# A change to a kernel

A Trainium2 kernel in raw Bass. Each change is traced through the code before it is run; then its result is given, and at the end why.

## The inputs

The reference program's inputs, by name, type and shape:

~~~text
x: float32 [32, 32, 128]
ctx_1024: float32 [32, 257, 128]
L0_xattn_wq: float32 [128, 128]
L0_xattn_bq: float32 [128]
L0_xattn_wk: float32 [128, 128]
L0_xattn_bk: float32 [128]
L0_xattn_wv: float32 [128, 128]
L0_xattn_bv: float32 [128]
L0_xattn_wo: float32 [128, 128]
L0_xattn_bo: float32 [128]
L0_attn_WA: float32 [128, 128]
L0_attn_WB: float32 [128, 128]
L0_attn_WAf: float32 [128, 128]
L0_attn_WBf: float32 [128, 128]
L0_attn_w1: float32 [1, 128]
L0_attn_w2: float32 [1, 128]
L0_attn_b: float32 [1]
L0_attn_Wc: float32 [1, 128]
L0_ffn_gate_kernel: float32 [128, 8]
L0_ffn_w0: float32 [8, 128, 512]
L0_ffn_w1: float32 [8, 128, 512]
L0_ffn_wo: float32 [8, 512, 128]
~~~

## The kernel

This version passes the check below. Parts that the changes do not touch are left out, as marked.

~~~python
from contextlib import ExitStack
import concourse.bass as bass
from concourse import mybir
F32 = mybir.dt.float32
F32R = mybir.dt.float32r
BF16 = mybir.dt.bfloat16
I32 = mybir.dt.int32
U32 = mybir.dt.uint32
ALU = mybir.AluOpType
ACT = mybir.ActivationFunctionType
AX = mybir.AxisListType
B, SQ, D = 32, 32, 128
SKV = 257
SKP = 258
HF = D // 2
KEYS = 256
H, HD = 16, 8
G, J = 4, 4
TOK = B * SQ
NT = TOK // 128
BPT = 128 // SQ
E, F, FC = 8, 512, 4
HALF = TOK // 2
HT = NT // 2
TOPK = 2
SLOT_TILES = (TOPK * TOK + E * 127) // 128
SLOT_BUFS = 4
TABLE_ROWS = TOPK * TOK
ROW = D + 2
EPS = 1e-5
Q_SCALE = float(HD) ** -0.5
W_Q0, W_Q1, W_K, W_V, W_O, W_B, W_BF = (slice(n * D, (n + 1) * D) for n in range(7))
V_BQ0, V_BQ1, V_BK, V_BV, V_W1, V_W2, V_B = (slice(n, n + 1) for n in range(7))
def build(nc, x, ctx_keys, ctx_last, weights, vectors, rows, gate, w01, wo, out):
    with ExitStack() as stack:
        def sb(name, shape, dt=F32):
            return stack.enter_context(nc.sbuf_tensor(name, shape, dt))
        def sem(name):
            return stack.enter_context(nc.semaphore(name))
        x_tok = sb("x_tok", [128, NT, D])
        x1_tok = sb("x1_tok", [128, NT, D])
        x2_tok = sb("x2_tok", [128, NT, D])
        w_sb = sb("w_sb", [128, 7 * D])
        vec_sb = sb("vec_sb", [128, 7])
        row_sb = sb("row_sb", [128, 1, D])
        gate_sb = sb("gate_sb", [128, E])
        last_sb = sb("last_sb", [128, B])
        last_rep = sb("last_rep", [128, B, SQ])
        ident = sb("ident", [128, 128])
        head_mask = sb("head_mask", [128, H // 2])
        expert_no = sb("expert_no", [128, E])
# ... lines 52 to 90 left out
        before = sb("before", [128, 128], BF16)
# ... lines 92 to 126 left out
        table = nc.dram_tensor("table", (TABLE_ROWS + 1, ROW), F32).ap()
        bank = [stack.enter_context(nc.psum_tensor(f"bank{n}", [128, 512], F32)) for n in range(8)]
# ... lines 129 to 133 left out
        w_in, vec_in, row_in, gate_in, last_in = (
            sem(n) for n in ("w_in", "vec_in", "row_in", "gate_in", "last_in"))
# ... lines 136 to 162 left out
        turn_gate_ready, mix_done, xf_ready, xb_ready, edges_ready, mix_turned, gamma_ready, u_x1_ready = (
            sem(n) for n in ("turn_gate_ready", "mix_done", "xf_ready", "xb_ready", "edges_ready", "mix_turned",
                             "gamma_ready", "u_x1_ready"))
# ... lines 166 to 172 left out
        def tile(t):
            return slice(t * 128, (t + 1) * 128)
        def half(n):
            return slice(n * HALF, (n + 1) * HALF)
        def half_tiles(n):
            return slice(n * HT, (n + 1) * HT)
        def half_batches(n):
            return slice(n * B // 2, (n + 1) * B // 2)
        def finish_attention(engine, own, t, between=None):
            heads = [128, t.stop - t.start, H, HD]
            att = att_tok[:, t, :].rearrange("p t (h d) -> p t h d", d=HD)
            vl = v_last[:, t, :].rearrange("p t (h d) -> p t h d", d=HD)
            own(engine.tensor_tensor(vl, vl, sum_last_tok[:, 1, t, :].unsqueeze(3).to_broadcast(heads), ALU.mult))
            own(engine.tensor_tensor(att, att, vl, ALU.add))
            if between:
                between()
            return engine.tensor_tensor(att, att, r_sum[:, t, :].unsqueeze(3).to_broadcast(heads), ALU.mult)
        def mixed(n, t):
            return bank[(6, 4)[n] + t // 2][:, (D + 1) * (t % 2):(D + 1) * (t % 2 + 1)]
        def slot_loads(s):
            return 16 * (s // SLOT_BUFS + 1)
        @block.sync
        def _(sp):
            for n in range(2):
                sp.dma_start(x_tok[:, half_tiles(n), :], x[half(n), :].rearrange("(t p) d -> p t d", p=128)
                             ).then_inc(x_in[n], 16)
            sp.dma_start(w_sb[:], weights).then_inc(w_in, 16)
            sp.dma_start(vec_sb[:], vectors).then_inc(vec_in, 16)
            sp.dma_start(last_sb[:], ctx_last).then_inc(last_in, 16)
            for k in range(BPT):
                sp.dma_start(ctx_sb[k][:], ctx_keys[:, k, :]).then_inc(ctx_in[k], 16)
            sp.dma_start(row_sb[:], rows.partition_broadcast(128)).then_inc(row_in, 16)
            sp.dma_start(gate_sb[:], gate).then_inc(gate_in, 16)
            sp.wait_ge(empty_ready, 1)
            sp.dma_start(table[TABLE_ROWS:TABLE_ROWS + 1, :], empty_row[0:1, :]).then_inc(table_stored, 16)
            sp.dma_start(w01_sb[:, 0, :, :], w01[0]).then_inc(expert_in, 16)
            sp.dma_start(wo_sb[:, 0, :, :], wo[0]).then_inc(expert_in, 16)
            with sp.Fori(1, B // BPT) as i:
                for k in range(BPT):
                    sp.wait_ge(kv_done, BPT * i + (k - BPT + 1))
                    sp.dma_start(ctx_sb[k][:], ctx_keys[:, BPT * i + k, :]).then_inc(ctx_in[k], 16)
                sp.dma_start(w01_sb[:, bass.ds(i, 1), :, :].rearrange("p e m f -> p (e m f)"),
                             w01[bass.ds(i, 1)].rearrange("e p m f -> p (e m f)")).then_inc(expert_in, 16)
                sp.dma_start(wo_sb[:, bass.ds(i, 1), :, :].rearrange("p e c d -> p (e c d)"),
                             wo[bass.ds(i, 1)].rearrange("e p c d -> p (e c d)")).then_inc(expert_in, 16)
            sp.wait_ge(x2_ready, 2)
            sp.dma_start(out.rearrange("(t p) d -> p t d", p=128), x2_tok[:]).then_inc(out_started, 16)
            for c in range(TOPK):
                if c == 1:
                    sp.wait_ge(twin_ready, 2)
                sp.wait_ge(top_w_ready, c + 1)
                sp.dma_start(table[TOK * c:TOK * (c + 1), :].rearrange("(t p) r -> p t r", p=128),
                             rows_tok[:, :, c, :]).then_inc(table_stored, 16)
            sp.wait_ge(out_done, 16 * SLOT_TILES)
        @block.gpsimd
        def _(pool):
            steps = [0]
            def own(ins):
                steps[0] += 1
                ins.then_inc(pool_step, 1)
                pool.wait_ge(pool_step, steps[0])
            def inverse_roots(nth):
                pool.wait_ge(var_ready, 2 * nth - 1)
                first = slice(0, HT)
                own(pool.tensor_tensor(rstd[:, first], var_eps[:, first], minus_half[:, first], ALU.pow))
                pool.tensor_tensor(shift[:], minus_mean[:], rstd[:, first], ALU.mult).then_inc(shift_ready, 1)
                pool.wait_ge(var_ready, 2 * nth)
                second = slice(HT, NT)
                pool.tensor_tensor(rstd[:, second], var_eps[:, second], minus_half[:, second], ALU.pow
                                   ).then_inc(rstd_ready, 1)
            own(pool.memset(minus_half[:], -0.5))
            inverse_roots(1)
            own(pool.memset(ident[:], 0.0))
            pool.affine_select(out=ident[:], in_=ident[:], compare_op=ALU.not_equal, fill=1.0, base=0,
                               pattern=[[-1, 128]], channel_multiplier=1).then_inc(consts_ready, 1)
            own(pool.memset(head_mask[:], 1.0))
# ... lines 249 to 276 left out
            pool.affine_select(out=expert_before[:], in_=expert_before[:], compare_op=ALU.is_gt, fill=0.0,
                               base=0, pattern=[[1, E], [-1, E]], channel_multiplier=0).then_inc(consts_ready, 1)
            pool.wait_ge(q_ready, 1)
            pool.wait_ge(kl_split_ready, 1)
            def batch(i, k, first=False):
                p = k % 2
                if not (first and k < 2):
                    pool.wait_ge(scores_done, G * BPT * i + G * (k - 1))
                q = q_twice[:, :, bass.ds(SQ * BPT * i + SQ * k, SQ)]
                pool.tensor_copy(q_now[p][:], q)
                pool.tensor_copy(q_parts[p][:, 0, :, :], q).then_inc(q_parts_ready, 1)
                pool.wait_ge(q_parts_ready, 2 * BPT * i + (2 * k + 1))
                pool.tensor_tensor(q_parts[p][:, 1, :, :], q_now[p][:], q_parts[p][:, 0, :, :], ALU.subtract
                                   ).then_inc(q_parts_ready, 1)
                pool.wait_ge(q_parts_ready, 2 * BPT * i + (2 * k + 2))
                shape = [128, 4, H // 2, SQ]
                pool.tensor_tensor(qbd_sb[p][:],
                                   q_parts[p][:].rearrange("p s h q -> p (s h) q").unsqueeze(2).to_broadcast(shape),
                                   head_mask[:].unsqueeze(1).unsqueeze(3).to_broadcast(shape),
                                   ALU.mult).then_inc(qbd_ready, 1)
                pool.tensor_copy(k_split[p][:, :, KEYS:SKP], k_last_split[:, :, bass.ds(BPT * i + k, 1), :]
                                 .rearrange("p h a n -> p h (a n)")).then_inc(k_last_ready, 1)
            def keep_last(i, k):
                pool.wait_ge(probs_ready, G * BPT * i + G * (k + 1))
                pool.tensor_copy(sum_last[:, 1, bass.ds(BPT * i + k, 1), :].rearrange("p a g -> p (a g)"),
                                 p_sb[k % 2][:, :, KEYS]).then_inc(last_kept, 1)
            batch(0, 0, True)
            batch(0, 1, True)
            pool.wait_ge(q_ready, 2)
            for k in range(2, BPT):
                batch(0, k, True)
                keep_last(0, k - 2)
            with pool.Fori(1, B // BPT) as i:
                for k in range(BPT):
                    batch(i, k)
                    if k < 2:
                        keep_last(i - 1, k + 2)
                    else:
                        keep_last(i, k - 2)
            pool.wait_ge(vec_in, 16)
            for m in range(2):
                pool.tensor_copy(turn_gate[m][:, 0:D], ident[:])
                pool.tensor_copy(turn_gate[m][:, D:D + 1], vec_sb[:, (V_W1, V_W2)[m]])
            pool.memset(turn_gate[2][:, D:D + 1], 0.0)
            last = pool.tensor_scalar(turn_gate[2][:, 0:D], ident[:], -1.0, None, ALU.mult)
            last.then_inc(turn_gate_ready, 1)
            pool.wait_ge(v_last_ready, 2)
            pool.wait_ge(sums_spread, 1)
            def between():
                keep_last(B // BPT - 1, 2)
                pool.wait_ge(sums_ready, 1)
            finish_attention(pool, own, slice(0, NT - 1), between).then_inc(att_ready, 1)
            keep_last(B // BPT - 1, 3)
            pool.wait_ge(row_in, 16)
            for n in range(2):
                pool.wait_ge(x_in[n], 16)
            pool.tensor_tensor(x1_tok[:], x_tok[:], row_sb[:, 0, :].unsqueeze(1).to_broadcast([128, NT, D]),
                               ALU.add).then_inc(xbo_ready, 1)
            inverse_roots(2)
            u = norm_ft[:].rearrange("p (b q) -> p b q", q=SQ)
            for n in range(2):
                b = half_batches(n)
                pool.wait_ge(norm_ft_ready[n], 2)
                pool.tensor_copy(xf_ft[:, b, 0:1], u[:, b, 0:1])
                pool.tensor_copy(xb_ft[:, b, SQ - 1:SQ], u[:, b, SQ - 1:SQ]).then_inc(edges_ready, 1)
            for n in range(2):
                t = half_tiles(n)
                pool.tensor_tensor(u_x1[:, t, :], norm_tok[:, t, :], x1_tok[:, t, :], ALU.add).then_inc(u_x1_ready, 1)
            inverse_roots(3)
            for n in range(2):
                t = half_tiles(n)
                pool.wait_ge(normed[n], 3)
                pool.tensor_copy(rows_tok[:, t, 1, 0:D], rows_tok[:, t, 0, 0:D]).then_inc(twin_ready, 1)
            def gather(s):
                pool.indirect_dma_start(slot_sb[s % SLOT_BUFS][:], None, table,
                                        bass.IndirectOffsetOnAxis(slot_row[:, s:s + 1], 0)
                                        ).then_inc(slot_in[s % SLOT_BUFS], 16)
            pool.wait_ge(table_stored, 16 * (TOPK + 1))
            pool.wait_ge(slot_row_ready, 1)
            for s in range(SLOT_BUFS):
                gather(s)
            last_token = pool.to_reg(TOK - 1)
            for s in range(SLOT_TILES):
                pool.wait_ge(y_ready, s + 1)
                if s == 0:
                    pool.wait_ge(out_started, 16)
                else:
                    pool.wait_ge(out_done, 16 * s)
                pool.indirect_dma_start(
                    out, bass.IndirectOffsetOnAxis(y_tok[s % 2][:], 0), y_sb[s % 2][:], None,
                    bounds_check=last_token, oob_is_err=False, compute_op=ALU.add).then_inc(out_done, 16)
                if s + SLOT_BUFS < SLOT_TILES:
                    pool.wait_ge(slot_turned, s + 1)
                    pool.wait_ge(meta_kept, s + 1)
                    gather(s + SLOT_BUFS)
        @block.scalar
        def _(act):
            def normalise(nth, src, dst):
                act.wait_ge(shift_ready, nth)
                for t in range(HT):
                    last = act.activation(dst[:, t, :], src[:, t, :], ACT.Identity, scale=rstd[:, t:t + 1],
                                          bias=shift[:, t:t + 1])
                last.then_inc(normed[0], 1)
            def features(nth, src_bank):
                act.wait_ge(norm_turned, 2 * nth - 1)
                act.activation(norm_ft[:, half(0)], src_bank[:], ACT.Copy).then_inc(norm_ft_ready[0], 1)
            act.wait_ge(pool_step, 1)
            act.activation(table_loader[:], minus_half[:, 0:1], ACT.Exp)
            act.wait_ge(vec_in, 16)
            act.wait_ge(kl_done, 1)
            act.activation(k_last[:], kv_bank[:, 0:B], ACT.Identity, bias=vec_sb[:, V_BK]).then_inc(kl_ready, 1)
            normalise(1, x_tok, norm_tok)
            features(1, bank[4])
            def last_values():
                for n in range(2):
                    act.wait_ge(v_last_done, n + 1)
                    act.activation(v_last[:, half_tiles(n), :].rearrange("p t d -> p (t d)"), bank[(7, 5)[n]][:],
                                   ACT.Copy).then_inc(v_last_ready, 1)
            def keys_values(i, k, first=False):
                act.wait_ge(kv_done, BPT * i + (k + 1))
                if not (first and k < 2):
                    act.wait_ge(k_split_ready, BPT * i + (k - 1))
                act.activation(k_sb[k % 2][:, 0:KEYS], kv_bank[:, 0:KEYS], ACT.Identity,
                               bias=vec_sb[:, V_BK]).then_inc(k_ready, 1)
                if not first:
                    act.wait_ge(pv_done, BPT * i + (k - BPT + 1))
                act.activation(v_sb[k][:].rearrange("p t d -> p (t d)"), kv_bank[:, KEYS:512],
                               ACT.Copy).then_inc(v_ready, 1)
            def softmax(i, k, first=False):
                p = k % 2
                if not (first and k < 2):
                    act.wait_ge(pt_done, 2 * BPT * i + 2 * (k - 1))
                    act.wait_ge(last_kept, BPT * i + (k - 1))
                for g in range(G):
                    act.wait_ge(max_ready, G * BPT * i + (G * k + g + 1))
                    act.activation(p_sb[p][:, g, :], s_bank[g][:, 0:SKV], ACT.Exp, bias=neg_max[p][:, g:g + 1],
                                   accum_out=sum_last[:, 0, bass.ds(BPT * i + k, 1), g]
                                   ).then_inc(probs_ready, 1)
            def turned(i, k, first=False):
                act.wait_ge(pt_done, 2 * BPT * i + 2 * (k + 1))
                if not (first and k < 2):
                    act.wait_ge(pv_done, BPT * i + (k - 1))
                act.activation(pt_sb[k % 2][:, 1, :], pt_bank[1][:], ACT.Copy).then_inc(pt1_ready, 1)
            def group(i, first=False, last=False):
                for k in range(BPT):
                    if first and k == 0:
                        keys_values(i, 0, True)
                        act.wait_ge(last_in, 16)
                        act.activation(last_rep[:], last_sb[:].unsqueeze(2).to_broadcast([128, B, SQ]), ACT.Copy
                                       ).then_inc(last_rep_ready, 1)
                        keys_values(i, 1, True)
                        last_values()
                    softmax(i, k, first)
                    if k < 2:
                        keys_values(i, k + 2, first)
                    elif not last:
                        keys_values(i + 1, k - 2)
                    turned(i, k, first)
            group(0, first=True)
            with act.Fori(1, B // BPT - 1) as i:
                group(i)
            group(B // BPT - 1, last=True)
            for n in range(2):
                act.wait_ge(att_turned, n + 1)
                act.activation(att_ft[:, half(n)], bank[n][:], ACT.Identity, bias=vec_sb[:, V_BV]).then_inc(att_ft_ready, 1)
            normalise(2, x1_tok, norm_tok)
            features(2, bank[4])
            for n in range(2):
                act.wait_ge(mix_done, 2 * n + 1)
                act.activation(xf_ft[:, half_batches(n), 1:SQ], bank[n][:].rearrange("p (b q) -> p b q", q=SQ)[:, :, 1:SQ],
                               ACT.Copy).then_inc(xf_ready, 1)
            for n in range(2):
                act.wait_ge(mix_turned, n + 1)
                for m in range(2):
                    gate_columns = bank[(6, 4)[n] + m][:, 0:2 * (D + 1)].rearrange("p (t c) -> p t c", c=D + 1)[:, :, D]
                    last = act.activation(gamma[:, HT * n + 2 * m:HT * n + 2 * m + 2], gate_columns, ACT.Sigmoid,
                                          bias=vec_sb[:, V_B])
                last.then_inc(gamma_ready, 1)
            normalise(3, x2_tok, rows_tok[:, :, 0, 0:D])
            features(3, bank[0])
            act.wait_ge(top_ready, 2)
            for c in range(TOPK):
                act.activation(rows_tok[:, :, c, D], top_d[:], ACT.Sigmoid,
                               scale=1.0 - 2.0 * c).then_inc(top_w_ready, 1)
            act.activation(table_loader[:], minus_half[:, 0:1], ACT.Silu)
            def slot_features(s):
                act.wait_ge(slot_turned, s + 1)
                if s >= 2:
                    act.wait_ge(up_half_done, s - 1)
                act.activation(slot_ft[s % 2][:], bank[7][:, 0:128], ACT.Copy).then_inc(slot_ft_ready, 1)
            slot_features(0)
            for s in range(SLOT_TILES):
                if s + 1 < SLOT_TILES:
                    slot_features(s + 1)
                act.wait_ge(gate_half_done, s + 1)
                if s >= 2:
                    act.wait_ge(hid_ready, s - 1)
                act.activation(silu_sb[s % 2][:], bank[s % 2][:], ACT.Silu).then_inc(silu_ready, 1)
        @block.tensor
        def _(pe):
            def keep_clock_up(products):
                for _ in range(products):
                    pe.matmul(bank[6][:], ident[:], w_sb[:, 0:512], start=True, stop=True)
            def turn(nth, n, src, dst):
                pe.wait_ge(normed[n], nth)
                for t in range(HT):
                    last = pe.transpose(dst[:, tile(t)], src[:, HT * n + t, :], ident[:])
                last.then_inc(norm_turned, 1)
            pe.wait_ge(last_in, 16)
            pe.wait_ge(w_in, 16)
            pe.matmul(kv_bank[:, 0:B], w_sb[:, W_K], last_sb[:], start=True, stop=True).then_inc(kl_done, 1)
            def keys_values(i, k, first=False):
                if first and k == 0:
                    pe.wait_ge(kl_ready, 1)
                else:
                    pe.wait_ge(k_ready, BPT * i + k)
                    pe.wait_ge(v_ready, BPT * i + k)
                pe.wait_ge(ctx_in[k], 16 * i + 16)
                pe.matmul(kv_bank[:, 0:KEYS], w_sb[:, W_K], ctx_sb[k][:], start=True, stop=True)
                for t in range(2):
                    last = pe.matmul(kv_bank[:, KEYS + 128 * t:KEYS + 128 * (t + 1)], ctx_sb[k][:, tile(t)],
                                     w_sb[:, W_V], start=True, stop=True)
                last.then_inc(kv_done, 1)
            def scores(i, k, first=False):
                pe.wait_ge(k_split_ready, BPT * i + (k + 1))
                pe.wait_ge(k_last_ready, BPT * i + (k + 1))
                pe.wait_ge(qbd_ready, BPT * i + (k + 1))
                for g in range(G):
                    if first and k == 0:
                        if g == 0:
                            pe.wait_ge(q_ready, 2)
                    else:
                        pe.wait_ge(probs_ready, G * BPT * i + (G * (k - 1) + g + 1))
                    half, heads = g // 2, slice(J * (g % 2), J * (g % 2 + 1))
                    for part in range(2):
                        last = pe.matmul(s_bank[g][:, 0:SKP],
                                         qbd_sb[k % 2][:, 2 * part + half, heads, :].rearrange("p h q -> p (h q)"),
                                         k_split[k % 2][:, half, :], start=(part == 0), stop=(part == 1))
                    last.then_inc(scores_done, 1)
            def turn_probs(i, k, first=False):
                pe.wait_ge(probs_ready, G * BPT * i + G * (k + 1))
                if first and k == 0:
                    pe.wait_ge(v_last_ready, 2)
                for t in range(2):
                    if not (first and k == 0):
                        pe.wait_ge((pt0_ready, pt1_ready)[t], BPT * i + k)
                    for g in range(G):
                        last = pe.transpose(pt_bank[t][:, tile(g)], p_sb[k % 2][:, g, tile(t)], ident[:])
                    last.then_inc(pt_done, 1)
            def weigh_values(i, k, first=False):
                pe.wait_ge(v_ready, BPT * i + (k + 1))
                pe.wait_ge(pt0_ready, BPT * i + (k + 1))
                pe.wait_ge(pt1_ready, BPT * i + (k + 1))
                if not (first and k == 0):
                    pe.wait_ge(o_taken, BPT * i + k)
                for g in range(G):
                    for t in range(2):
                        last = pe.matmul(o_bank[:, tile(g)], pt_sb[k % 2][:, t, tile(g)], v_sb[k][:, t, :],
                                         start=(t == 0), stop=(t == 1))
                last.then_inc(pv_done, 1)
            def group(i, first=False, last=False):
                for k in range(BPT):
                    more = not (last and k == BPT - 1)
                    after = (i, k + 1) if k < BPT - 1 else (i + 1, 0)
                    turn_probs(i, k, first)
                    if more:
                        scores(*after)
                    if k == 0:
                        keys_values(i, 3)
                    elif not last:
                        keys_values(i + 1, k - 1)
                    weigh_values(i, k, first)
            keys_values(0, 0, True)
            pe.wait_ge(consts_ready, 1)
            for n in range(2):
                turn(1, n, norm_tok, bank[4 + n])
            for n in range(2):
                pe.wait_ge(norm_ft_ready[n], 1)
                for h in range(2):
                    pe.matmul(bank[2 * n + h][:], w_sb[:, (W_Q0, W_Q1)[h]], norm_ft[:, half(n)],
                              start=True, stop=True).then_inc(q_done, 1)
            keys_values(0, 1)
            pe.wait_ge(last_rep_ready, 1)
            for t in range(NT):
                last = pe.matmul(bank[(7, 5)[t // HT]][:, tile(t % HT)],
                                 last_rep[:, BPT * t:BPT * (t + 1), :].rearrange("p b q -> p (b q)"),
                                 w_sb[:, W_V], start=True, stop=True)
                if t % HT == HT - 1:
                    last.then_inc(v_last_done, 1)
            scores(0, 0, True)
            keys_values(0, 2)
            group(0, first=True)
            with pe.Fori(1, B // BPT - 1) as i:
                group(i)
            group(B // BPT - 1, last=True)
            pe.wait_ge(att_ready, 1)
            def turn_att(t):
                return pe.transpose(bank[t // HT][:, tile(t % HT)], att_tok[:, t, :], ident[:])
            def output_product(n):
                pe.wait_ge(att_ft_ready, n + 1)
                for t in range(HT):
                    last = pe.matmul(bank[2 + n][:, tile(t)], att_ft[:, tile(HT * n + t)], w_sb[:, W_O],
                                     start=True, stop=True)
                last.then_inc(wo_done, 1)
            for t in range(HT):
                last = turn_att(t)
            last.then_inc(att_turned, 1)
            for t in range(HT, NT - 1):
                turn_att(t)
            output_product(0)
            pe.wait_ge(last_att_ready, 1)
            turn_att(NT - 1).then_inc(att_turned, 1)
            output_product(1)
            keep_clock_up(3)
            for n in range(2):
                turn(2, n, norm_tok, bank[4 + n])
            for n in range(2):
                pe.wait_ge(norm_ft_ready[n], 2)
                for m in range(2):
                    pe.matmul(bank[2 * m + n][:], w_sb[:, (W_B, W_BF)[m]], norm_ft[:, half(n)],
                              start=True, stop=True).then_inc(mix_done, 1)
            pe.wait_ge(turn_gate_ready, 1)
            for n in range(2):
                pe.wait_ge(xf_ready, n + 1)
                pe.wait_ge(xb_ready, n + 1)
                pe.wait_ge(edges_ready, n + 1)
                for t in range(HT):
                    b = slice(BPT * (HT * n + t), BPT * (HT * n + t + 1))
                    tokens = (xf_ft[:, b, :].rearrange("p b q -> p (b q)"), xb_ft[:, b, :].rearrange("p b q -> p (b q)"),
                              norm_ft[:, tile(HT * n + t)])
                    for m in range(3):
                        last = pe.matmul(mixed(n, t), tokens[m], turn_gate[m][:], start=(m == 0), stop=(m == 2))
                last.then_inc(mix_turned, 1)
            pe.wait_ge(gate_in, 16)
            for n in range(2):
                turn(3, n, rows_tok[:, :, 0, 0:D], bank[n])
            for n in range(2):
                pe.wait_ge(norm_ft_ready[n], 3)
                for t in range(HT):
                    last = pe.matmul(bank[2 + n][:, E * t:E * (t + 1)], norm_ft[:, tile(HT * n + t)], gate_sb[:],
                                     start=True, stop=True)
                last.then_inc(logits_done, 1)
            pe.wait_ge(chosen_ready, 1)
            pe.wait_ge(consts_ready, 10)
            pe.matmul(bank[6][:, 0:NT * E], before[:], chosen[:].rearrange("p t e -> p (t e)"),
                      start=True, stop=False, skip_group_check=True)
            for t in range(1, NT):
                last = pe.matmul(bank[6][:, t * E:NT * E], ones[:],
                                 chosen[:, 0:NT - t, :].rearrange("p t e -> p (t e)"),
                                 start=False, stop=(t == NT - 1), skip_group_check=True)
            last.then_inc(ranks_done, 1)
            for t in range(NT):
                last = pe.matmul(bank[7][:, 128:128 + E], ones[:], chosen[:, t, :], start=(t == 0),
                                 stop=(t == NT - 1))
            last.then_inc(ranks_done, 1)
            for n in range(TOPK * NT):
                if n % NT == 0:
                    pe.wait_ge(at_slot_ready, n // NT + 1)
                for part in range(2):
                    last = pe.matmul(bank[5][:, 0:SLOT_TILES], at_slot[:, n, :], row_in_tile[:, part, n, :],
                                     start=(n == 0 and part == 0), stop=(n == TOPK * NT - 1 and part == 1))
            last.then_inc(slot_row_done, 1)
            def turn_slots(s):
                pe.wait_ge(slot_in[s % SLOT_BUFS], slot_loads(s))
                if s >= 1:
                    pe.wait_ge(slot_ft_ready, s)
                pe.transpose(bank[7][:, 0:128], slot_sb[s % SLOT_BUFS][:, 0:D], ident[:]).then_inc(slot_turned, 1)
            def half_hidden(s, m):
                if m == 0:
                    pe.wait_ge(slot_ft_ready, s + 1)
                if s >= 2:
                    pe.wait_ge((silu_ready, hid_ready)[m], s - 1)
                pe.matmul(bank[2 * m + s % 2][:], slot_ft[s % 2][:],
                          w01_sb[:, bass.ds(expert[s], 1), m, :].rearrange("p e f -> p (e f)"),
                          start=True, stop=True).then_inc((gate_half_done, up_half_done)[m], 1)
            def turn_hidden(s):
                pe.wait_ge(hid_ready, s + 1)
                if s >= 1:
                    pe.wait_ge(hid_ft_ready, s)
                for c in range(FC):
                    last = pe.transpose(bank[4][:, tile(c)], hid_sb[s % 2][:, tile(c)], ident[:])
                last.then_inc(hid_turned, 1)
            def project(s):
                pe.wait_ge(hid_ft_ready, s + 1)
                if s >= 1:
                    pe.wait_ge(y_ready, s)
                for c in range(FC):
                    last = pe.matmul(bank[5][:, 0:D], hid_ft[s % 2][:, c, :],
                                     wo_sb[:, bass.ds(expert[s], 1), c, :].rearrange("p e d -> p (e d)"),
                                     start=(c == 0), stop=(c == FC - 1))
                last.then_inc(y_done, 1)
            pe.wait_ge(tile_expert_ready, 1)
            pe.wait_ge(expert_in, 32 * E)
            expert = {}
            def load_expert(s):
                expert[s] = pe.value_load(tile_expert[0:1, s:s + 1], min_val=0, max_val=E - 1)
            load_expert(0)
            turn_slots(0)
            for s in range(SLOT_TILES):
                half_hidden(s, 0)
                if s + 1 < SLOT_TILES:
                    load_expert(s + 1)
                if s >= 1:
                    turn_hidden(s - 1)
                if s + 1 < SLOT_TILES:
                    turn_slots(s + 1)
                half_hidden(s, 1)
                if s >= 1:
                    project(s - 1)
            turn_hidden(SLOT_TILES - 1)
            project(SLOT_TILES - 1)
        @block.vector
        def _(dve):
            steps = [0]
            def own(ins):
                steps[0] += 1
                ins.then_inc(dve_step, 1)
                dve.wait_ge(dve_step, steps[0])
            def statistics(n, src):
                for t in range(HT * n, HT * (n + 1)):
                    last = dve.bn_stats(stats[:, t, :], src[:, t, :])
                own(last)
                for t in range(HT * n, HT * (n + 1)):
                    last = dve.bn_aggr(mean_var[:, t, :], stats[:, t, :])
                own(last)
                if n == 0:
                    dve.tensor_scalar(minus_mean[:], mean_var[:, 0:HT, 0], -1.0, None, ALU.mult)
                dve.tensor_scalar(var_eps[:, half_tiles(n)], mean_var[:, half_tiles(n), 1], EPS, None, ALU.add
                                  ).then_inc(var_ready, 1)
            def normalise(nth, src, dst):
                dve.wait_ge(rstd_ready, nth)
                for t in range(HT, NT):
                    last = dve.tensor_scalar(dst[:, t, :], src[:, t, :], mean_var[:, t, 0:1],
                                             rstd[:, t:t + 1], ALU.subtract, ALU.mult)
                last.then_inc(normed[1], 1)
            def features(nth, src_bank):
                dve.wait_ge(norm_turned, 2 * nth)
                dve.tensor_copy(norm_ft[:, half(1)], src_bank[:]).then_inc(norm_ft_ready[1], 1)
            for n in range(2):
                dve.wait_ge(x_in[n], 16)
                statistics(n, x_tok)
            normalise(1, x_tok, norm_tok)
            dve.wait_ge(kl_ready, 1)
            halves = [(slice(HF * h, HF * (h + 1)), slice(HF * (1 - h), HF * (2 - h))) for h in range(2)]
            dve.tensor_copy(k_last_split[:, :, :, 1], k_last[:].unsqueeze(1).to_broadcast([128, 2, B]))
            for h, (same, _) in enumerate(halves):
                last = dve.tensor_copy(k_last_split[same, h, :, 0], k_last[same, :])
            own(last)
            for h, (same, other) in enumerate(halves):
                last = dve.tensor_tensor(k_last_split[other, h, :, 0], k_last[same, :],
                                         k_last_split[same, h, :, 0], ALU.subtract)
            last.then_inc(kl_split_ready, 1)
            features(1, bank[5])
            def queries():
                dve.wait_ge(vec_in, 16)
                for n in range(2):
                    for h in range(2):
                        dve.wait_ge(q_done, 1 + 2 * n + h)
                        last = dve.tensor_scalar(q_twice[:, h, half(n)], bank[2 * n + h][:],
                                                 vec_sb[:, (V_BQ0, V_BQ1)[h]], Q_SCALE, ALU.add, ALU.mult)
                    last.then_inc(q_ready, 1)
            def split_keys(i, k, first=False):
                p = k % 2
                dve.wait_ge(k_ready, BPT * i + (k + 1))
                if not (first and k < 2):
                    dve.wait_ge(scores_done, G * BPT * i + G * (k - 1))
                for h, (same, _) in enumerate(halves):
                    last = dve.tensor_copy(k_split[p][same, h, 0:KEYS], k_sb[p][same, :])
                last.then_inc(k_high_ready, 1)
                dve.wait_ge(k_high_ready, BPT * i + (k + 1))
                for h, (same, other) in enumerate(halves):
                    last = dve.tensor_tensor(k_split[p][other, h, 0:KEYS], k_sb[p][same, :], k_split[p][same, h, 0:KEYS],
                                             ALU.subtract)
                last.then_inc(k_split_ready, 1)
            def maxima(i, k, groups=range(G)):
                for g in groups:
                    dve.wait_ge(scores_done, G * BPT * i + (G * k + g + 1))
                    dve.tensor_reduce(neg_max[k % 2][:, g:g + 1], s_bank[g][:, 0:SKV], AX.X, ALU.max,
                                      negate=True).then_inc(max_ready, 1)
            def turned(i, k, first=False):
                dve.wait_ge(pt_done, 2 * BPT * i + (2 * k + 1))
                if not (first and k < 2):
                    dve.wait_ge(pv_done, BPT * i + (k - 1))
                dve.tensor_copy(pt_sb[k % 2][:, 0, :], pt_bank[0][:]).then_inc(pt0_ready, 1)
            def take_output(i, k):
                dve.wait_ge(pv_done, BPT * i + (k + 1))
                for j in range(J):
                    src = diagonal(o_bank, j)
                    dst = att_tok[SQ * k:SQ * (k + 1), bass.ds(i, 1), :].rearrange(
                        "p t (g j d) -> p (t g) j d", g=G, j=J)[:, :, j, :]
                    last = dve.tensor_copy(dst, src)
                last.then_inc(o_taken, 1)
            def diagonal(tensor, j):
                ap = tensor[SQ * j:SQ * (j + 1), HD * j:HD * (j + 1)].copy()
                (row, p), (one, d) = ap.ap
                return bass.AP(ap.tensor, ap.offset, [[row, p], [128 + J * HD, G], [one, d]])
            def spread_sums(t, js, ks):
                for j in js:
                    for k in ks:
                        src = sum_last[SQ * j:SQ * (j + 1), :, BPT * t.start:BPT * t.stop, :].rearrange(
                            "p s (t k) g -> p s t k g", k=BPT)[:, :, :, k, :]
                        dst = sum_last_tok[SQ * k:SQ * (k + 1), :, t, :].rearrange(
                            "p s t (g j) -> p s t g j", j=J)[:, :, :, :, j]
                        copy = dve.tensor_copy(dst, src)
                return copy
            earlier_tiles, last_tile = slice(0, NT - 1), slice(NT - 1, NT)
            def group(i, first=False, last=False):
                for k in range(BPT):
                    if first and k == 0:
                        split_keys(0, 0, True)
                        queries()
                        maxima(0, 0)
                        split_keys(0, 1, True)
                    more = not (last and k == BPT - 1)
                    after = (i, k + 1) if k < BPT - 1 else (i + 1, 0)
                    ahead = 1 if more and not (last and k > 0) else 0
                    if ahead:
                        maxima(*after, range(0, ahead))
                    turned(i, k, first)
                    if more:
                        maxima(*after, range(ahead, G))
                    if k < 2:
                        split_keys(i, k + 2, first)
                    elif not last:
                        split_keys(i + 1, k - 2)
                    if last and k == 2:
                        dve.wait_ge(sums_spread, 1)
                        dve.reciprocal(r_sum[:, earlier_tiles, :], sum_last_tok[:, 0, earlier_tiles, :]
                                       ).then_inc(sums_ready, 1)
                    if last and k == 3:
                        dve.wait_ge(last_kept, B - 2)
                        spread_sums(last_tile, range(J), (0, 1))
                    take_output(i, k)
                    if last and k < 2:
                        if k == 0:
                            dve.wait_ge(last_kept, B - BPT)
                        copy = spread_sums(earlier_tiles, (2 * k, 2 * k + 1), range(BPT))
                        if k == 1:
                            copy.then_inc(sums_spread, 1)
                    if last and k == 3:
                        dve.wait_ge(last_kept, B - 1)
                        spread_sums(last_tile, range(J), (2,))
            group(0, first=True)
            with dve.Fori(1, B // BPT - 1) as i:
                group(i)
            group(B // BPT - 1, last=True)
            dve.wait_ge(last_kept, B)
            own(spread_sums(last_tile, range(J), (3,)))
            dve.wait_ge(v_last_ready, 2)
            own(dve.reciprocal(r_sum[:, last_tile, :], sum_last_tok[:, 0, last_tile, :]))
            finish_attention(dve, own, last_tile).then_inc(last_att_ready, 1)
            dve.wait_ge(xbo_ready, 1)
            for n in range(2):
                dve.wait_ge(wo_done, n + 1)
                part = x1_tok[:, half_tiles(n), :].rearrange("p t d -> p (t d)")
                own(dve.tensor_tensor(part, bank[2 + n][:], part, ALU.add))
                statistics(n, x1_tok)
            normalise(2, x1_tok, norm_tok)
            features(2, bank[5])
            for n in range(2):
                dve.wait_ge(mix_done, 2 * n + 2)
                dve.tensor_copy(xb_ft[:, half_batches(n), 0:SQ - 1],
                                bank[2 + n][:].rearrange("p (b q) -> p b q", q=SQ)[:, :, 1:SQ]).then_inc(xb_ready, 1)
            for n in range(2):
                dve.wait_ge(gamma_ready, n + 1)
                dve.wait_ge(u_x1_ready, n + 1)
                for t in range(HT):
                    last = dve.scalar_tensor_tensor(out=x2_tok[:, HT * n + t, :], in0=mixed(n, t)[:, 0:D],
                                                    scalar=gamma[:, HT * n + t:HT * n + t + 1],
                                                    in1=u_x1[:, HT * n + t, :], op0=ALU.mult, op1=ALU.add)
                last.then_inc(x2_ready, 1)
                dve.wait_ge(x2_ready, n + 1)
                statistics(n, x2_tok)
            normalise(3, x2_tok, rows_tok[:, :, 0, 0:D])
            features(3, bank[1])
            for n in range(2):
                dve.wait_ge(logits_done, n + 1)
                own(dve.tensor_copy(logits[:, half_tiles(n), :].rearrange("p t e -> p (t e)"), bank[2 + n][:, 0:HT * E]))
                for t in range(HT * n, HT * (n + 1)):
                    last = dve.max(top[:, t, :], logits[:, t, :])
                own(last)
                dve.tensor_tensor(top_d[:, half_tiles(n)], top[:, half_tiles(n), 0], top[:, half_tiles(n), 1],
                                  ALU.subtract).then_inc(top_ready, 1)
                for t in range(HT * n, HT * (n + 1)):
                    last = dve.max_index(top_at[:, t, :], top[:, t, :], logits[:, t, :])
            own(last)
            dve.wait_ge(consts_ready, 10)
            te = [128, NT, E]
            for c in range(TOPK):
                last = dve.tensor_tensor(pick[:, c, :, :], expert_no[:].unsqueeze(1).to_broadcast(te),
                                         top_at[:, :, c:c + 1].to_broadcast(te), ALU.is_equal)
            own(last)
            dve.tensor_tensor(chosen[:], pick[:, 0, :, :], pick[:, 1, :, :], ALU.add).then_inc(chosen_ready, 1)
            ee = [128, E, E]
            dve.wait_ge(ranks_done, 2)
            own(dve.tensor_tensor(square[:], bank[7][:, 128:128 + E].unsqueeze(2).to_broadcast(ee),
                                  tile_starts[:].unsqueeze(1).to_broadcast(ee), ALU.is_gt))
            own(dve.tensor_reduce(n_tiles[:], square[:], AX.X, ALU.add))
# ... lines 875 to 906 left out
            def keep_meta(s):
                dve.wait_ge(slot_in[s % SLOT_BUFS], slot_loads(s))
                dve.tensor_copy(slot_meta[:, s, :], slot_sb[s % SLOT_BUFS][:, D:ROW]).then_inc(meta_kept, 1)
            def hidden_features(s):
                dve.wait_ge(hid_turned, s + 1)
                if s >= 2:
                    dve.wait_ge(y_done, s - 1)
                dve.tensor_copy(hid_ft[s % 2][:].rearrange("p c r -> p (c r)"), bank[4][:]).then_inc(hid_ft_ready, 1)
            def weigh_output(s):
                dve.wait_ge(y_done, s + 1)
                dve.wait_ge(meta_kept, s + 1)
                if s >= 2:
                    dve.wait_ge(out_done, 16 * (s - 1))
                dve.tensor_copy(y_tok[s % 2][:], slot_meta[:, s, 1:2])
                dve.tensor_scalar(y_sb[s % 2][:], bank[5][:, 0:D], slot_meta[:, s, 0:1], None,
                                  ALU.mult).then_inc(y_ready, 1)
# ... lines 923 to 938 left out
def kernel(**inputs):
# ... lines 940 to 945 left out
    arrays = {
# ... lines 947 to 951 left out
        "vectors": np.stack([np.tile(bq[0:HF], 2), np.tile(bq[HF:D], 2), a["L0_xattn_bk"], a["L0_xattn_bv"], a["L0_attn_w1"][0], a["L0_attn_w2"][0],
# ... lines 953 to 960 left out
    args = [nc.dram_tensor(name, v.shape, mybir.dt.from_np(v.dtype), kind="ExternalInput").ap()
            for name, v in arrays.items()]
    out = nc.dram_tensor("out", (TOK, D), F32, kind="ExternalOutput").ap()
# ... lines 964 to 967 left out
~~~

## The check

Each version is built for the chip and then run in the instruction-level simulator with its race detector on. The run must end, and the outputs must be finite and agree with the reference within bounds. A version can fail by a data race, a semaphore race, a deadlock, NaN or inf, wrong values, a read of memory that it has not written, or a refusal by the build. The simulator fills memory that was never written with NaN and refuses most reads of bytes that still belong to an earlier tile.

## Change 1, to the kernel above

~~~diff
--- before.py
+++ after.py
@@ -608,6 +608,7 @@
                         last = pe.matmul(mixed(n, t), tokens[m], turn_gate[m][:], start=(m == 0), stop=(m == 2))
                 last.then_inc(mix_turned, 1)
             pe.wait_ge(gate_in, 16)
+            keep_clock_up(4)
             for n in range(2):
                 turn(3, n, rows_tok[:, :, 0, 0:D], bank[n])
             for n in range(2):
@@ -671,6 +672,7 @@
             def load_expert(s):
                 expert[s] = pe.value_load(tile_expert[0:1, s:s + 1], min_val=0, max_val=E - 1)
             load_expert(0)
+            keep_clock_up(4)
             turn_slots(0)
             for s in range(SLOT_TILES):
                 half_hidden(s, 0)
~~~

### Trace

1. The diff, in order.
 - Hunk 1 adds `keep_clock_up(4)` on the PE after the mixing loop and `pe.wait_ge(gate_in, 16)`, before `turn(3, ...)`. It issues four matmuls that write all 512 columns of `bank[6]` and read `ident` and `w_sb[:, 0:512]`. It adds no semaphore wait or increment.
 - Hunk 2 adds the same call after `load_expert(0)` and before `turn_slots(0)`. The bank and operands are the same.

2. Operands. The helper is `pe.matmul(bank[6][:], ident[:], w_sb[:, 0:512], start=True, stop=True)`. Stationary is [128,128] F32, moving is [128,512] F32, and the output is [128,512] F32, which is 2048 bytes, one bank. `w_sb` has 7*128 = 896 columns, so 0:512 is inside. The PE has passed `w_in` 16 at its start and `consts_ready` 1 before its first `turn`, where `ident` is finished. No printed line rewrites `w_sb` or `ident` afterwards. The operands are legal and written.

3. Contents of `bank[6]` at hunk 1. `mixed(n, t)` returns `bank[(6, 4)[n] + t // 2][:, 129*(t % 2):129*(t % 2 + 1)]`. For n=0, t=0 gives bank 6 columns 0:129, t=1 gives bank 6 columns 129:258, and t=2 and 3 give bank 7. For n=1 the banks are 4 and 5. Bank 6 therefore holds the finished mix of tiles 0 and 1 when `mix_turned` reaches 1. The new matmuls overwrite columns 0:512, both tiles included.

4. Readers of that bank.
 - ACT, n=0: after `act.wait_ge(mix_turned, 1)` it reads `bank[(6, 4)[n] + m][:, 0:2 * (D + 1)]`, column D of each tile. For m=0 that is bank 6, columns 128 and 257. Only after m=1 does it increment `gamma_ready`.
 - DVE, n=0: after `gamma_ready` 1 and `u_x1_ready` 1 it reads `mixed(0, 0)[:, 0:D]` and `mixed(0, 1)[:, 0:D]` in `scalar_tensor_tensor`, then increments `x2_ready` after t=3.

5. Does anything hold the PE until those reads finish? Between the n=0 mix and the new matmuls it waits for `xf_ready` 2, `xb_ready` 2, `edges_ready` 2 and `gate_in` 16.
 - `xf_ready` 2 comes from ACT's loop before its `mix_turned` wait.
 - `xb_ready` 2 comes from DVE's loop before its `gamma_ready` wait.
 - `edges_ready` 2 comes from Pool, before `u_x1`.
 - `gate_in` is a load issued near the kernel's start.
 None follows a read of bank 6. The PE never waits for `gamma_ready` or `x2_ready` here.

6. Could the later wait in `turn` cover it? In the kernel above, `turn(3, 0, ...)` begins with `pe.wait_ge(normed[0], 3)`. That increment comes from ACT's `normalise(3)`, behind `shift_ready` 3, which follows DVE statistics of x2 half 0. The chain would place bank 6's reads first, and the next old writer of bank 6, the ranks product, comes later still behind `chosen_ready`. The new call sits before `turn`, so this chain does not reach it.

7. Timing by hand. After `mix_turned` 1 the PE issues 12 matmuls for n=1, then the four fillers. The DVE reads need an ACT activation pair, `gamma_ready` and `u_x1_ready` first. Even if ACT happened to read early, nothing orders the DVE read against the filler writes. The Trainium skill's PSUM page says two engines on one bank and quadrant at once is a collision, so bank 6 is exposed both as overwritten data and as a bank conflict. If the fillers win, `x2_tok` tiles 0 and 1 take columns of `w_sb`, since `ident` passes them through: finite but wrong numbers, after the race itself.

8. The earlier `keep_clock_up(3)`, between `output_product(1)` and `turn(2, ...)`, comes before any mix is placed in bank 6, so it does not bear on this fault.

9. Hunk 2. Bank 6 last held the ranks in columns 0:64. Its DVE reader is in the left-out lines, so the exact order is partly left out. The PE has already passed `at_slot_ready` 2 and `tile_expert_ready` 1. In the slot loop `half_hidden` uses banks 0 to 3, `turn_hidden` bank 4, `project` bank 5 and `turn_slots` bank 7, so bank 6 meets no printed reader afterwards. No fault is shown here.

10. Weighing. Neither hunk adds a wait, so no new deadlock or semaphore race follows. The fault met first is hunk 1's unordered write of bank 6 against the ACT gate-column reads and, most plainly, the DVE `mixed(0, t)` reads. It is present whatever the timing, with wrong values only a consequence. The race detector is expected to report it.

Verdict before the run: it fails with a data race (chance of passing: 3 in 100).

### Result

The version failed with a data race.

~~~text
PsumBankConflict: PSUM bank conflict (core 0): PE WRITE(bank6) and the earlier Activation READ(bank6) both use PSUM bank 6, partitions 0-31, and nothing orders them: the earlier instruction is Activation instruction #244 and engine PE is only synchronized with Activation instructions through #243.
Prior Instruction I-1039 : ACT Activation wait:S[mix_turned]>=1 out=[dt.float32@gamma_set:[[8, 128], [1, 2]]] in=[dt.float32@bank6_set+128:[[512, 128], [129, 2]], dt.float32@vec_sb_set+6:[[7, 128], [1, 1]], 1, 0] func=ActivationFunctionType.Sigmoid 
Current Instruction I-1876 :  PE Matmult wait:S[gate_in]>=16 out=[dt.float32@bank6_set:[[512, 128], [1, 512]]] in=[dt.float32@w_sb_set:[[896, 128], [1, 512]], dt.float32@ident_set:[[128, 128], [1, 128]]] start_tensor_calc=True stop_tensor_calc=True tile_size=(128, 128) tile_position=(0, 0) 
~~~

## Trying a fix

Steps 4 and 5 found it: I-1876, hunk 1's first filler, overwrites `bank6` against I-1039, ACT's gate-column read, #244, while the PE is synchronized through #243. Both new calls need a bank already read; bank 0 is, by `xf_ready` 2 and then `norm_ft_ready[0]` 3.

~~~diff
--- before.py
+++ after.py
@@ -475,7 +475,7 @@
         @block.tensor
         def _(pe):
-            def keep_clock_up(products):
+            def keep_clock_up(products, dst=bank[6]):
                 for _ in range(products):
-                    pe.matmul(bank[6][:], ident[:], w_sb[:, 0:512], start=True, stop=True)
+                    pe.matmul(dst[:], ident[:], w_sb[:, 0:512], start=True, stop=True)
             def turn(nth, n, src, dst):
                 pe.wait_ge(normed[n], nth)
@@ -609,5 +609,5 @@
                 last.then_inc(mix_turned, 1)
             pe.wait_ge(gate_in, 16)
-            keep_clock_up(4)
+            keep_clock_up(4, bank[0])
             for n in range(2):
                 turn(3, n, rows_tok[:, :, 0, 0:D], bank[n])
@@ -673,5 +673,5 @@
                 expert[s] = pe.value_load(tile_expert[0:1, s:s + 1], min_val=0, max_val=E - 1)
             load_expert(0)
-            keep_clock_up(4)
+            keep_clock_up(4, bank[0])
             turn_slots(0)
             for s in range(SLOT_TILES):
~~~

At the first call bank 0's mix product has been read by ACT before `xf_ready` 1. At the second, `features(3, bank[0])` has finished before `norm_ft_ready[0]` 3, for which the PE waited. The next users, `turn(3, 0, ...)` and `half_hidden(0, 0)`, overwrite all of bank 0 in PE order before anyone reads it. No count or space changes; the small remaining risk is an access to bank 0 in left-out lines. Chance of passing: 95 in 100.

The patched version passed the check.

The run confirms that both fillers may write bank 0 under the check; the patched version was not run on a chip. The patch cures the fault, adds no wait and keeps all eight matmuls. Moving the second call was a precaution: no run tested its hunk alone, nor showed it unsafe on bank 6. The older `keep_clock_up(3)` stays on bank 6, ahead of any mix, and needs no mending.

## Why change 1 failed

The deciding rule, stated by the message, is that a PE write must be ordered after another engine's earlier read of the same bank on the same partitions. Before the change `turn(3, 0, ...)` and `chosen_ready` put the next bank 6 write behind those reads.

A chip could be harmed too: the Trainium skill's PSUM page makes simultaneous PE and ACT or DVE use of a bank and quadrant a `PSUM_COLLISION`, and a filler that lands first destroys unread mix data (not run).

The trace in hindsight. The forecast was right. Step 5 decided it, by listing the PE's waits and showing that none follows a read of bank 6; step 4 names the ACT read that the message reports. Step 10 puts the DVE reads foremost, while the message names the ACT read; the DVE pair is unordered in the code as well but was not reported. Step 9 rests partly on left-out lines for the reader of the ranks. The results do not settle it, since the failing run stopped at the first call and the patched version moves the second call to bank 0.

To carry over. When filler matmuls are added to a PE stream, find the other engines' last reads and writes of the data in the bank they overwrite and check that a wait the PE has already passed follows them; a wait placed just after the filler, as in `turn`, does not order the filler itself.
